# A change to a kernel

A Trainium2 kernel in raw Bass. Each change is traced through the code before it is run; then its result is given, and at the end why.

## The kernel

This version passes the check below. Parts that the changes do not touch are left out, as marked.

~~~python
from contextlib import ExitStack
import concourse.bass as bass
from concourse import mybir
N, D = 10000, 1024
E = 5000
HID, H = 256, 4
HD = HID // H
NE, EH = 8, 64
P, J = 125, 4
G = P * J
NG = N // G
KD = D // 128
KH = HID // 128
MF = NE * EH // 128
HALF = 512
# ... lines 16 to 19 left out
CB = 4
# ... lines 21 to 27 stand in the diff
MAPW = 100
HV = HID + H
FAR = -1.0e38
PAIRS = NE * NE
CAP = 10240
# ... lines 33 to 42 stand in the diff
ALU = mybir.AluOpType
ACT = mybir.ActivationFunctionType
AX = mybir.AxisListType
def wait(engine, sem, value):
    if isinstance(value, int) and value <= 0:
        return
    engine.wait_ge(sem, value)
def build(nc, x, src, dst, rms_w, w_down, wl, wr, att, w_up, tok, w1, b1, w2, b2, w3, b3, out):
    ctx = ExitStack()
    with ctx:
        origin = (nc.sbuf_base + 31) // 32 * 32
        def put(name, shape, dt, at):
            return nc.alloc_sbuf_tensor_at(name, shape, dt, offset=origin + at)
        def run_of(at, *items):
            made = []
            for name, shape, dt in items:
                made.append(put(name, shape, dt, at))
                size = 2 if dt == BF16 else 4
                for n in shape[1:]:
                    size *= n
                at += (size + 31) // 32 * 32
            return (*made, at)
        def sem(name):
            return ctx.enter_context(nc.semaphore(name))
        psum = ctx.enter_context(nc.psum_tensor("psum", [128, 8 * HALF], F32))
        bank = [psum[:, HALF * i:HALF * (i + 1)] for i in range(8)]
        table = nc.dram_tensor("node_table", [TABLE, 2 * HID], F32)
        where_from = nc.dram_tensor("where_from", [N, 1], I32)
        rows_x1 = nc.dram_tensor("rows_x1", [N, ROW], F32)
        lists = nc.dram_tensor("lists", [(PAIRS + 1) * CAP, 1], I32)
        (att_bc, stat, mv, var, rstd, nbias, tok_st, tok_c, s0, sig, neg_half, pos_half, rmsw, tie, pair_mask,
         tri, not_before, ones, base, bcap, summing, m2_hi, m2_lo, from_idx, tok_id, score, rank, sel, slot,
         t_col, dup_mask, dup_rest, scat_idx, row_of_edge, idx_now, row_now, atb) = run_of(
# ... lines 76 to 82 left out
            ("bcap", [P, PAIRS], F32), ("summing", [128, NE], F32), ("m2_hi", [128, KH, NE], F32R),
            ("m2_lo", [128, KH, NE], F32R), ("from_idx", [P, NG, J], I32), ("tok_id", [P, NG, J], I32),
            ("score", [P, J, NE], F32), ("rank", [P, J, NE], F32), ("sel", [P, J, NE], F32),
# ... lines 86 to 92 stand in the diff
            ("dst_col", [P + 1, NC], F32), ("dst_next_col", [P, NC], F32), ("src_idx", [P, NC], I32),
            ("dst_idx", [P, NC], I32), ("trash", [P, 1], F32),
# ... lines 95 to 97 left out
        (beats, ties, onehot, steps, slot_f, edges_end) = run_of(
            atb,
            ("beats", [P, J, NE, NE], F32), ("ties", [P, J, NE, NE], F32), ("onehot", [P, 2, J, PAIRS], F32R),
            ("steps", [P, J, PAIRS], F32), ("slot_f", [P, J], F32))
        (gl1, h1_hi, h1_lo, gl2, h2_hi, h2_lo, sel_st, routed_end) = run_of(
            0,
            ("gl1", [128, TT], F32), ("h1_hi", [128, TT], F32R), ("h1_lo", [128, TT], F32R),
# ... lines 105 to 115 stand in the diff
            ("w1_tab", [128, NE, 2, KD, EH], F32R))
# ... lines 117 to 124 stand in the diff
            ("axt_hi", [128, 4, G], F32R), ("axt_lo", [128, 4, G], F32R),
            ("ht_hi", [128, 2, KH, G], F32R), ("ht_lo", [128, 2, KH, G], F32R),
            ("trow", [P, 2, J * 2 * HID], F32),
            ("wd_hi", [128, KD, HID], F32R), ("wd_lo", [128, KD, HID], F32R),
            ("wlr_hi", [128, KH, 2 * HID], F32R), ("wlr_lo", [128, KH, 2 * HID], F32R))
        wd_raw = put("wd_raw", [128, KD, HID], F32, a_end - 2 * KH * 2 * HID * 4 - KD * HID * 4)
        wlr_raw = put("wlr_raw", [128, KH, 2 * HID], F32, a_end - KH * 2 * HID * 4)
# ... lines 132 to 149 left out
        (smat, tot, rden, lsb, carry, _) = run_of(
            at4,
            ("smat", [P + 1, 2, CB, P], F32), ("tot", [P, CB, H], F32),
# ... lines 153 to 175 stand in the diff
        a_xn, a_tp, a_hi, a_lo, a_mm = sem("a_xn"), sem("a_tp"), sem("a_hi"), sem("a_lo"), sem("a_mm")
# ... lines 177 to 186 left out
        wd_split, wlr_split, b_flags = sem("wd_split"), sem("wlr_split"), sem("b_flags")
# ... lines 188 to 193 left out
        tok_centred, sent_put, consts_v = sem("tok_centred"), sem("sent_put"), sem("consts_v")
# ... lines 195 to 221 stand in the diff
        t_half = table[:, :].rearrange("n (a d) -> (n a) d", a=2)
        t_edge = t_half[2 * N:2 * N + E, :].rearrange("(p c) d -> p c d", p=P)
# ... lines 224 to 226 left out
        UP, T_C, SC, RK = bank[0:4], bank[4:6], bank[6], bank[7]
# ... lines 228 to 234 stand in the diff
                "p (k c d) -> p k c d", k=2, c=CG)
        WP0, WPIECES = 4, 2 * KH + KD
# ... lines 237 to 250 left out
        def pairs(engine, body, peeled=1):
# ... lines 252 to 261 left out
        def _(sp):
# ... lines 263 to 328 left out
            with sp.Fori(0, NB // 2) as i:
                for par in range(2):
# ... lines 331 to 350 stand in the diff
                                 ).then_inc(x1_put[b], 16)
            for g in range(NG):
                if 1 <= g and g + 2 < NG:
# ... lines 354 to 402 stand in the diff
            pool.memset(tok_st[:, :, :].bitcast(F32), 0.0)
            pool.memset(ident[:, :], 0.0).then_inc(consts, 1)
# ... lines 405 to 407 left out
            pool.memset(neg_half[:, :], -0.5).then_inc(setup_p, 1)
# ... lines 409 to 441 left out
            def rstd_a(g, par):
                pool.wait_ge(a_var, g + 1)
                pool.tensor_tensor(rstd[:, par, :], var[:, par, :], neg_half[:, :], ALU.pow).then_inc(a_rstd, 1)
                pool.tensor_tensor(sig[:, bass.ds(g, 1), :].rearrange("p a j -> p (a j)"), var[:, par, :],
                                   pos_half[:, :], ALU.pow).then_inc(a_sig, 1)
            def body(g, par):
                if has(g, 2):
                    rstd_a(g + 2, par)
                if isinstance(g, int) and g == 0:
# ... lines 451 to 461 stand in the diff
                        in_=row_now[:, q:q + 1], in_offset=None, bounds_check=N - 1, oob_is_err=False
# ... lines 463 to 469 stand in the diff
            for par in range(2):
                pool.wait_ge(t_stored[par], T_STORED[par])
            pool.wait_ge(setup_v, 9)
            for b in range(NBG):
# ... lines 474 to 477 left out
                for q in range(CG):
                    c = CG * b + q
                    pool.indirect_dma_start(
                        out=xls[0:P, c, 0:HID], out_offset=None, in_=t_half[0:2 * N, :],
                        in_offset=bass.IndirectOffsetOnAxis(ap=src_idx[:, c:c + 1], axis=0)
                    ).then_inc(gathered[t], 16)
                    pool.indirect_dma_start(
                        out=td[:, t, q, :], out_offset=None, in_=table[0:N, :],
                        in_offset=bass.IndirectOffsetOnAxis(ap=dst_idx[:, c:c + 1], axis=0)
                    ).then_inc(gathered[t], 16)
# ... lines 488 to 503 stand in the diff
                pool.wait_ge(c_slot, g + 1)
                if g == 0:
                    pool.wait_ge(sent_put, 16 * ((PAIRS + 1) * CAP // (128 * SENT)))
                for j in range(J):
# ... lines 508 to 518 stand in the diff
            gather_rows(0)
            gather_rows(1)
# ... lines 521 to 560 stand in the diff
        @block.scalar
        def _(act):
            def norm(g, par, j):
                act.wait_ge(a_nb, g + 1)
                wait(act, a_tp, KD * (g - 1))
                act.activation(axn[:, par, j, :], ax[:, par, D * j:D * (j + 1)], ACT.Identity,
                               bias=nbias[:, par, j:j + 1], scale=rstd[:, par, j:j + 1]).then_inc(a_xn, 1)
# ... lines 568 to 608 left out
            act.activation(tok_st[:, :, 0:NE], tok_t, ACT.Copy).then_inc(tok_split, 1)
            for j in range(J):
                norm(0, 0, j)
# ... lines 612 to 618 stand in the diff
# ... lines 619 to 622 left out
                for rows in (slice(0, SPLIT), slice(SPLIT, P)):
                    act.dma_start(t_g[NG - 1, rows, columns], trow[rows, 1, columns]).then_inc(t_stored[1], 16)
            def split_piece(b):
                if b == WP0:
                    act.wait_ge(raw_wc, 16 * (1 + KD))
                hi, _, raw = weight_piece(b - WP0)
# ... lines 629 to 646 left out
            with act.Fori(0, NB) as b:
                for q in range(CB):
                    for h in range(H):
                        piece = xld[:, bass.ds(CB * b + q, 1), HD * h:HD * (h + 1)].rearrange("p c d -> p (c d)")
                        last = act.activation(piece, piece, ACT.Copy,
                                              scale=pexp[:, 1, h, bass.ds(CB * b + q, 1)])
                last.then_inc(b_self, 1)
            def split_agg(g):
                for m in range(KH):
# ... lines 656 to 685 stand in the diff
                                   scale=xb[:, b, s, D:D + 1]).then_inc(r_xn, 1)
            def high_r(t, q):
                act.wait_ge(r_tp, 4 * t + q + 1)
                wait(act, r_h1, 4 * (t - 1) + q + 1)
                act.activation(xt_hi[:, 2 * q:2 * q + 2, :].rearrange("p k n -> p (k n)"), T_R[q % 2], ACT.Copy
                               ).then_inc(r_hi, 1)
# ... lines 692 to 698 left out
            def gelu_2(t, pair):
# ... lines 700 to 704 left out
                act.activation(h2_hi[:, t % 2, :], gl2[:, :], ACT.Copy).then_inc(r_h2hi, 1)
# ... lines 706 to 709 left out
            def choose(t, pair):
                wait(act, r_y, 4 * (t - 1))
                act.activation(sel_st[:, t % 2, :],
                               sel_t[:, :, :].rearrange("p i j -> p (i j)")[:, bass.ds(pair, 1)].broadcast_to([128, 128]),
# ... lines 714 to 736 stand in the diff
                j, n = piece // 2, piece % 2
                dve.bn_stats(stat[:, j, 6 * n:6 * n + 6],
                             src_tile[:, HALF * n:HALF * (n + 1)]).then_inc(done, 1)
            def moments(g, par, bn_sem, aggr_sem, var_sem, scale, shift):
                dve.wait_ge(bn_sem, 8 * (g + 1))
                dve.sem_inc(turns, 1)
                for j in range(J):
                    last = dve.bn_aggr(mv[:, par, j, :], stat[:, j, :])
                last.then_inc(aggr_sem, 1)
                dve.wait_ge(aggr_sem, g + 1)
                dve.tensor_scalar(var[:, par, :], mv[:, par, :, 1], scale, shift, ALU.mult, ALU.add
                                  ).then_inc(var_sem, 1)
# ... lines 749 to 1015 left out
            def finish(b, par):
# ... lines 1017 to 1030 left out
                dve.tensor_tensor(by_head, by_head, rden[:, :, :].unsqueeze(3).broadcast_to([P, CB, H, HD]),
                                  ALU.mult).then_inc(b_out, 1)
# ... lines 1033 to 1039 left out
            for par in range(2):
# ... lines 1041 to 1070 stand in the diff
            def sum_score(g):
                dve.wait_ge(c_scm, g + 1)
                dve.tensor_tensor(score[:, :, :], s0[:, g, :, :], SC[0:P, 0:J * NE].rearrange("p (j e) -> p j e", j=J),
                                  ALU.add).then_inc(c_score, 1)
# ... lines 1075 to 1089 left out
            def pick(g):
                dve.wait_ge(c_route, 7 * g + 5)
                dve.tensor_scalar(sel[:, :, :], rank[:, :, :], 2.0, None, ALU.is_lt).then_inc(c_route, 1)
# ... lines 1093 to 1106 left out
            def slots(g):
                dve.wait_ge(c_prod, 2 * g + 1)
                dve.tensor_reduce(slot_f[:, :], steps[:, :, :], AX.X, ALU.add).then_inc(c_prod, 1)
            def slot_numbers(g):
                dve.wait_ge(c_prod, 2 * g + 2)
                wait(dve, list_put[g % 2], 16 * J * (g // 2))
                dve.tensor_copy(slot[:, g % 2, :], slot_f[:, :]).then_inc(c_slot, 1)
            for m in range(KH):
                low_agg(0, m)
# ... lines 1116 to 1146 stand in the diff
            slot_numbers(NG - 1)
# ... lines 1148 to 1150 left out
            dve.tensor_tensor(count, ranks[:, 0, :], bcap[:, :], ALU.subtract).then_inc(r_col, 1)
            dve.wait_ge(r_col, 1)
            dve.tensor_scalar(tiles_of.bitcast(I32), count, float(TT - 1), None, ALU.add).then_inc(r_col, 1)
# ... lines 1154 to 1185 left out
            def low_r(t, q):
                dve.wait_ge(r_hi, 4 * t + q + 1)
                dve.tensor_tensor(xt_lo[:, 2 * q:2 * q + 2, :].rearrange("p k n -> p (k n)"), T_R[q % 2],
                                  xt_hi[:, 2 * q:2 * q + 2, :].rearrange("p k n -> p (k n)").bitcast(F32),
                                  ALU.subtract).then_inc(r_lo, 1)
# ... lines 1191 to 1199 left out
            def result(t, u):
# ... lines 1201 to 1203 left out
                dve.scalar_tensor_tensor(piece, Y[u], 0.5, piece, ALU.mult, ALU.add).then_inc(r_res, 1)
            def first_of(t):
                return dve.value_load(tile_tab[0:1, 1, t:t + 1], min_val=0, max_val=SLOTS - 1)
            def second_of(t):
                return dve.value_load(tile_tab[0:1, 2, t:t + 1], min_val=0, max_val=SLOTS - 1)
            def stage_w1(t, a, e):
                wait(dve, r_h1, 4 * (t - 1))
                dve.tensor_copy(
                    st_w1[:, t % 2, :, :, EH * a:EH * (a + 1)].rearrange("p v k h -> p (v k) h"),
# ... lines 1213 to 1232 stand in the diff
                more = t + 1 < NT
                low_r(t, 2)
                low_r(t, 3)
# ... lines 1236 to 1256 stand in the diff
        def _(pe):
# ... lines 1258 to 1261 left out
            def small_setup():
                pe.wait_ge(setup_v, 3)
# ... lines 1264 to 1289 left out
            def left_right(g, par, j):
                if j == 0:
# ... lines 1292 to 1298 stand in the diff
                    last = product(X_A[j % 2][0:P, :], (ht_hi[:, par, m, rows], ht_lo[:, par, m, rows]),
                                   (wlr_hi[:, m, :], wlr_lo[:, m, :]), m == 0, m == KH - 1)
                last.then_inc(a_lr, 1)
            def body(g, par):
                for k in range(KD):
                    if k + 2 < KD:
                        turn(g, par, k + 2)
                    pe.wait_ge(a_lo, KD * g + k + 1)
# ... lines 1307 to 1418 left out
            with pe.Fori(1, NB // 2) as i:
# ... lines 1420 to 1430 stand in the diff
                pe.wait_ge(c_alo, KH * (g + 1))
                wait(pe, c_score, g)
                for j in range(J):
                    rows = slice(P * j, P * (j + 1))
# ... lines 1435 to 1492 left out
            def turn_r(t, q):
                wait(pe, r_lo, 4 * t + q - 1)
                if q == 0:
                    pe.wait_ge(r_xn, NS * (t + 1))
                for k in range(2):
                    for s in range(NS):
                        last = pe.transpose(T_R[q % 2][:, TT * k + 128 * s:TT * k + 128 * (s + 1)],
                                            xn[s][:, 128 * (2 * q + k):128 * (2 * q + k + 1)], ident[:, :])
                last.then_inc(r_tp, 1)
            def hidden1(t, q):
                pe.wait_ge(r_lo, 4 * t + q + 1)
                if q == 0:
                    pe.wait_ge(r_w1, 2 * (t + 1))
# ... lines 1506 to 1510 left out
            def hidden2(t):
                pe.wait_ge(r_w2, t + 1)
# ... lines 1513 to 1553 stand in the diff
# ... lines 1554 to 1568 left out
~~~

## The check

Each version is built for the chip and then run in the instruction-level simulator with its race detector on. The run must end, and the outputs must be finite and agree with the reference within bounds. A version can fail by a data race, a semaphore race, a deadlock, NaN or inf, wrong values, a read of memory that it has not written, or a refusal by the build. The simulator fills memory that was never written with NaN and refuses most reads of bytes that still belong to an earlier tile.

## Change 1, to the kernel above

~~~diff
--- before.py
+++ after.py
@@ -21,7 +21,6 @@
 NB = NC // CB
 SPLIT = 112
 LN_EPS, RMS_EPS = 1e-5, 1e-6
-ROOT_D = 32
 SLOPE = 0.2
 TABLE = N + E // 2
 CPG = NC // NG
@@ -33,10 +32,10 @@
 TT = 256
 NS = TT // 128
 NT = (N + NE * (NE - 1) // 2 * (TT - 1)) // TT
-NX, NI = 4, 8
+NX, NI, AHEAD = 8, 16, 5
+NOLD, NR, N3 = 4, 4, 3
 ROW = D + 8
 SLOTS = NE - 1
-BUNDLE = 2 * D + 2 * 128
 LAST_PAIR = (NE - 2) * NE + NE - 1
 SENT = 520
 F32, F32R, BF16, I32 = mybir.dt.float32, mybir.dt.float32r, mybir.dt.bfloat16, mybir.dt.int32
@@ -86,7 +85,6 @@
             ("slot", [P, 2, J], I32), ("t_col", [P, 1], F32), ("dup_mask", [2 * NE, 1], F32),
             ("dup_rest", [2 * NE, 1], F32), ("scat_idx", [P, NC], I32), ("row_of_edge", [P, NC], I32),
             ("idx_now", [P, J], I32), ("row_now", [P, CPG], I32))
-        squares = put("squares", [P, D], F32, HID * 4 + J * 12 * 4 + 2 * J * 2 * 4 + 3 * 2 * J * 4)
         (dst_col, dst_next_col, src_idx, dst_idx, trash, last_of_chunk, eq_last, earlier,
          pe_pair, pexp, flags, through, chunk_flags, at0) = run_of(
             atb,
@@ -105,11 +103,12 @@
             ("gl2", [128, TT], F32), ("h2_hi", [128, 2, TT], F32R), ("h2_lo", [128, 2, TT], F32R),
             ("sel_st", [128, 2, 128], F32R))
         xn1, xn_end = run_of(routed_end, ("xn1", [128, D], F32))
-        (ident, b3_hl, sel_t, b1p, b2p, b_raw, tile_tab, idx_in, at1) = run_of(
+        idx_in = put("idx_in", [128, NI, NS], I32, edges_end)
+        (ident, b3_hl, sel_t, b1p, b2p, b_raw, tile_tab, at1) = run_of(
             at0,
             ("ident", [128, 128], F32), ("b3_hl", [128, D], F32R), ("sel_t", [128, NE, NE], F32),
             ("b1p", [128, NE, NE], F32), ("b2p", [128, NE, NE], F32), ("b_raw", [128, 2, NE], F32),
-            ("tile_tab", [1, 4, NT], I32), ("idx_in", [128, NI, NS], I32))
+            ("tile_tab", [1, 4, NT], I32))
         wup_hi, wup_lo, w1_tab, at2 = run_of(
             at1,
             ("wup_hi", [128, KH, D], F32R), ("wup_lo", [128, KH, D], F32R),
@@ -117,8 +116,8 @@
         wup_raw = put("wup_raw", [128, KH, D], F32, at1 + KH * D * 4)
         w1_raw = put("w1_raw", [128, NE, 2, KD, EH], F32, at1 + 2 * KH * D * 4)
         xt_hi, xt_lo, _ = run_of(at1, ("xt_hi", [128, KD, TT], F32R), ("xt_lo", [128, KD, TT], F32R))
-        experts, at3 = run_of(at2, ("experts", [128, SLOTS, BUNDLE], F32R))
-        experts_raw = put("experts_raw", [128, SLOTS, BUNDLE], F32, at2)
+        w2_tab, at3 = run_of(at2, ("w2_tab", [128, SLOTS, 2 * EH], F32R))
+        w2_raw = put("w2_raw", [128, SLOTS, 2 * EH], F32, at2)
         (ax, axn, axt_hi, axt_lo, ht_hi, ht_lo, trow, wd_hi, wd_lo, wlr_hi, wlr_lo, a_end) = run_of(
             at2,
             ("ax", [P, 2, J * D], F32), ("axn", [P, 2, J, D], F32),
@@ -153,23 +152,23 @@
             ("rden", [P, CB, H], F32), ("lsb", [NC, HV], F32), ("carry", [NC, HV], F32))
         (cx1, cx2, agg, aggt_hi, aggt_lo, c_end) = run_of(
             at3,
-            ("cx1", [P, J, ROW], F32), ("cx2", [P, J, ROW], F32), ("agg", [P, J, HID], F32),
+            ("cx1", [P, J, ROW], F32), ("cx2", [P, J, ROW], F32), ("agg", [P, 2, J, HID], F32),
             ("aggt_hi", [128, 2, KH, G], F32R), ("aggt_lo", [128, 2, KH, G], F32R))
         at_cx0 = (nc.sbuf_usable_end - origin - J * ROW * 4) // 32 * 32
         cx = [put("cx0", [P, J, ROW], F32, at_cx0), cx1, cx2]
-        xb, st_w1, st_half, xn0, r_end = run_of(
+        xb, xn0, w3_raw, st_w1, st_w2, st_w3, r_end = run_of(
             at3,
-            ("xb", [128, NX, NS, ROW], F32), ("st_w1", [128, 2, 2, KD, 128], F32R),
-            ("st_half", [128, 2, BUNDLE], F32R), ("xn0", [128, D], F32))
-        tail = put("tail", [128, NX * NS * ROW], F32, at3)
+            ("xb", [128, NX, NS, ROW], F32), ("xn0", [128, D], F32), ("w3_raw", [128, N3, D], F32),
+            ("st_w1", [128, 2, 2, KD, 128], F32R), ("st_w2", [128, 2, 2, 128], F32R), ("st_w3", [128, N3, 2, D], F32R))
+        tail = put("tail", [128, NOLD * NS * ROW], F32, at3)
         xn = [xn0, xn1]
-        assert c_end <= at_cx0 and edges_end <= at0 and xn_end <= at0, (c_end, at_cx0, edges_end, xn_end, at0)
+        assert c_end <= at_cx0 and edges_end + NI * NS * 4 <= at0 and xn_end <= at0, (c_end, at_cx0, edges_end, xn_end, at0)
         assert origin + max(a_end, b_end, r_end) <= nc.sbuf_usable_end, (a_end, b_end, r_end, nc.sbuf_usable_end - origin)
         consts = sem("consts")
         raw_idx, raw_small, raw_wa, raw_wlr, raw_wc = (
             sem("raw_idx"), sem("raw_small"), sem("raw_wa"), sem("raw_wlr"), sem("raw_wc"))
-        raw_dst_row, raw_w3 = sem("raw_dst_row"), sem("raw_w3")
-        setup_v, setup_t, setup_s, setup_p = sem("setup_v"), sem("setup_t"), sem("setup_s"), sem("setup_p")
+        raw_dst_row, raw_w2 = sem("raw_dst_row"), sem("raw_w2")
+        setup_v, setup_t, setup_p = sem("setup_v"), sem("setup_t"), sem("setup_p")
         first_loaded = [sem(f"first_loaded{j}") for j in range(J)]
         ax_loaded = [sem("ax_loaded0"), sem("ax_loaded1")]
         a_bn, a_aggr, a_var, a_rstd, a_nb = sem("a_bn"), sem("a_aggr"), sem("a_var"), sem("a_rstd"), sem("a_nb")
@@ -195,27 +194,28 @@
         wupt_tp, wupt_cp, m2_mm, m2_split = sem("wupt_tp"), sem("wupt_cp"), sem("m2_mm"), sem("m2_split")
         cx_loaded = [sem(f"cx_loaded{b}") for b in range(3)]
         x1_put = [sem(f"x1_put{b}") for b in range(3)]
-        agg_loaded, list_put = sem("agg_loaded"), [sem("list_put0"), sem("list_put1")]
+        agg_loaded = [sem("agg_loaded0"), sem("agg_loaded1")]
+        list_put = [sem("list_put0"), sem("list_put1")]
         cleared = sem("cleared")
         c_atp, c_ahi, c_alo, c_scm, c_up, c_upv = (
             sem("c_atp"), sem("c_ahi"), sem("c_alo"), sem("c_scm"), sem("c_up"), sem("c_upv"))
-        c_mean, c_var, c_rstd, c_nb = sem("c_mean"), sem("c_var"), sem("c_rstd"), sem("c_nb")
+        c_bn, c_aggr, c_var, c_rstd, c_nb = sem("c_bn"), sem("c_aggr"), sem("c_var"), sem("c_rstd"), sem("c_nb")
         c_score, c_route, c_oh = sem("c_score"), sem("c_route"), sem("c_oh")
         c_rk1, c_prod, c_rk2, c_slot = sem("c_rk1"), sem("c_prod"), sem("c_rk2"), sem("c_slot")
-        half_hi, half_lo = sem("half_hi"), sem("half_lo")
-        turns, turns_p = sem("turns"), sem("turns_p")
+        w2_hi, w2_lo = sem("w2_hi"), sem("w2_lo")
+        turns = sem("turns")
         r_col, r_row, r_tab = sem("r_col"), sem("r_row"), sem("r_tab")
-        idx_loaded = [sem(f"idx_loaded{b}") for b in range(NX)]
+        idx_loaded = [sem(f"idx_loaded{b}") for b in range(2)]
         r_clear = sem("r_clear")
-        rows_in = [sem(f"rows_in{b}") for b in range(NX)]
-        rows_out = [sem(f"rows_out{b}") for b in range(NX)]
+        rows_in = [sem(f"rows_in{b}") for b in range(NR)]
+        rows_out = [sem(f"rows_out{b}") for b in range(NR)]
         r_xn, r_tp, r_hi, r_lo, r_h1, r_g1, r_h1hi, r_h1lo = (
             sem("r_xn"), sem("r_tp"), sem("r_hi"), sem("r_lo"), sem("r_h1"), sem("r_g1"), sem("r_h1hi"),
             sem("r_h1lo"))
         r_h2, r_g2, r_h2hi, r_h2lo, r_y, r_res = (
             sem("r_h2"), sem("r_g2"), sem("r_h2hi"), sem("r_h2lo"), sem("r_y"), sem("r_res"))
-        r_w1, r_w2, r_w3, r_sel = sem("r_w1"), sem("r_w2"), sem("r_w3"), sem("r_sel")
-        w2_up, w3_up = sem("w2_up"), sem("w3_up")
+        r_w1, r_w2, r_w3hi, r_w3lo, r_sel = sem("r_w1"), sem("r_w2"), sem("r_w3hi"), sem("r_w3lo"), sem("r_sel")
+        w2_up, w3_in = sem("w2_up"), sem("w3_in")
         x_g = x.rearrange("(g p j) d -> g p (j d)", p=P, j=J)
         out_g = out.rearrange("(g p j) d -> g p (j d)", p=P, j=J)
         t_g = table[0:N, :].rearrange("(g p j) d -> g p (j d)", p=P, j=J)
@@ -228,7 +228,8 @@
         T_R, H1, H2, Y = bank[0:2], bank[2], bank[3], bank[4:8]
         ranks = RK[0:P, 0:J * PAIRS].rearrange("p (j b) -> p j b", j=J)
         x1_g = rows_x1[:, :].rearrange("(g p j) d -> g p (j d)", p=P, j=J)
-        HALF_PARTS = [(slice(0, D), slice(D, 2 * D)), (slice(2 * D, 2 * D + 128), slice(2 * D + 128, BUNDLE))]
+        def w2_part(t, a):
+            return st_w2[EH * a:EH * (a + 1), t % 2, :, EH * a:EH * (a + 1)]
         S0 = 3
         def messages(par):
             return psum[0:P, 2 * CG * HID * par:2 * CG * HID * (par + 1)].rearrange(
@@ -331,20 +332,13 @@
                     store_rows(2 * i + par, par)
             for par in range(2):
                 sp.wait_ge(rows_stored[par], 16 * (NB // 2))
-            sp.wait_ge(cleared, 2)
+            sp.wait_ge(cleared, 1)
             load_cx(1)
             load_cx(2)
-            sp.wait_ge(cleared, 1)
-            def load_half(s):
-                for a in range(2):
-                    rows = slice(EH * a, EH * (a + 1))
-                    sp.dma_start(experts_raw[rows, s, D:2 * D], w3[s + a]).then_inc(raw_w3, 16)
-                    sp.dma_start(experts_raw[rows, s, 2 * D + 128 + EH * a:2 * D + 128 + EH * (a + 1)], w2[s + a]
-                                 ).then_inc(raw_w3, 16)
             def store_x1(g):
                 sp.wait_ge(c_nb, g + 1)
                 if g < 3:
-                    sp.wait_ge(cleared, 3)
+                    sp.wait_ge(cleared, 2)
                 b = g % 3
                 for rows in (slice(0, SPLIT), slice(SPLIT, P)):
                     sp.dma_start(x1_g[g, rows, :], cx[b][rows, :, :].rearrange("p j d -> p (j d)")
@@ -354,49 +348,57 @@
                     sp.wait_ge(x1_put[(g - 1) % 3], 32 * ((g - 1) // 3 + 1))
                     load_cx(g + 2)
                 store_x1(g)
-                if 0 <= g - 1 < SLOTS:
-                    load_half(g - 1)
+                if g == 1:
+                    for a in range(2):
+                        sp.dma_start(w2_raw[EH * a:EH * (a + 1), :, EH:2 * EH],
+                                     w2[a:a + SLOTS].rearrange("e h k -> h e k")).then_inc(raw_w2, 16)
             def load_list(t):
                 off = sp.value_load(tile_tab[0:1, 0, t:t + 1], min_val=0, max_val=(PAIRS + 1) * CAP - TT)
-                wait(sp, rows_out[t % NX], 32 * (t // NX - 1))
-                wait(sp, idx_loaded[t % NX], 16 * (t // NX))
+                if t >= NI:
+                    sp.wait_ge(rows_out[(t - NI) % NR], 32 * ((t - NI) // NR + 1))
+                wait(sp, idx_loaded[t % 2], 16 * (t // 2))
                 sp.dma_start(idx_in[:, t % NI, :],
                              lists[bass.ds(off, TT), :].rearrange("(p s) a -> p (s a)", s=NS)
-                             ).then_inc(idx_loaded[t % NX], 16)
+                             ).then_inc(idx_loaded[t % 2], 16)
             def upper_w2(t):
                 slot = sp.value_load(tile_tab[0:1, 2, t:t + 1], min_val=0, max_val=SLOTS - 1)
                 wait(sp, r_h2, t - 1)
                 wait(sp, w2_up, 16 * t)
-                sp.dma_start(st_half[EH:2 * EH, t % 2, 2 * D:BUNDLE].bitcast(F32),
-                             experts[EH:2 * EH, bass.ds(slot, 1), 2 * D:BUNDLE].rearrange("p a b -> p (a b)").bitcast(F32)
+                sp.dma_start(w2_part(t, 1).bitcast(F32),
+                             w2_tab[EH:2 * EH, bass.ds(slot, 1), :].rearrange("p a (v k) -> p (a v) k", v=2).bitcast(F32)
                              ).then_inc(w2_up, 16)
-            def upper_w3(t):
-                slot = sp.value_load(tile_tab[0:1, 2, t:t + 1], min_val=0, max_val=SLOTS - 1)
-                wait(sp, r_y, 4 * (t - 1))
-                wait(sp, w3_up, 16 * t)
-                sp.dma_start(st_half[EH:2 * EH, t % 2, 0:2 * D].bitcast(F32),
-                             experts[EH:2 * EH, bass.ds(slot, 1), 0:2 * D].rearrange("p a b -> p (a b)").bitcast(F32)
-                             ).then_inc(w3_up, 16)
+            def load_w3(t):
+                for a in range(2):
+                    slot = sp.value_load(tile_tab[0:1, 1 + a, t:t + 1], min_val=0, max_val=SLOTS - 1)
+                    if a == 0:
+                        wait(sp, r_w3lo, t - N3 + 1)
+                        wait(sp, w3_in, 32 * t)
+                    sp.dma_start(w3_raw[EH * a:EH * (a + 1), t % N3, :],
+                                 w3[bass.ds(slot + a, 1), :, :].rearrange("e h n -> (e h) n")).then_inc(w3_in, 16)
             sp.wait_ge(r_tab, 1)
             for par in range(2):
                 sp.wait_ge(list_put[par], 16 * J * (NG // 2))
-            load_list(0)
-            load_list(1)
-            sp.wait_ge(half_lo, 2 * SLOTS)
-            sp.wait_ge(x1_put[0], 32 * ((NG + 2) // 3))
+            for t in range(AHEAD):
+                load_list(t)
+            for b in range(3):
+                sp.wait_ge(x1_put[b], 32 * ((NG - b + 2) // 3))
+            load_w3(0)
+            load_w3(1)
+            sp.wait_ge(w2_lo, 1)
+            sp.wait_ge(cleared, 3)
             upper_w2(0)
-            upper_w3(0)
-            load_list(2)
-            load_list(3)
+            load_w3(2)
+            load_list(AHEAD)
+            load_list(AHEAD + 1)
             for t in range(NT):
                 if t + 1 < NT:
                     upper_w2(t + 1)
-                if t >= 1:
-                    upper_w3(t)
-                if t + 4 < NT:
-                    load_list(t + 4)
-            for b in range(NX):
-                sp.wait_ge(rows_out[b], 32 * ((NT - b + NX - 1) // NX))
+                if t + N3 < NT:
+                    load_w3(t + N3)
+                if t + AHEAD + 2 < NT:
+                    load_list(t + AHEAD + 2)
+            for b in range(NR):
+                sp.wait_ge(rows_out[b], 32 * ((NT - b + NR - 1) // NR))
         @block.gpsimd
         def _(pool):
             pool.memset(idx_rows[:, :, :], -1)
@@ -451,11 +453,11 @@
                     late_consts()
                     pool.wait_ge(setup_v, 9)
                 pool.wait_ge(map_put, 16 * (CPG * g + 1))
-                pool.sem_inc(turns_p, 1)
+                pool.sem_inc(turns, 1)
                 pool.tensor_copy(idx_now[:, 0:CPG], scat_idx[:, bass.ds(CPG * g, CPG)])
                 pool.tensor_copy(row_now[:, :], row_of_edge[:, bass.ds(CPG * g, CPG)]).then_inc(map_copied, 1)
                 pool.wait_ge(map_copied, g + 1)
-                pool.sem_inc(turns_p, 1)
+                pool.sem_inc(turns, 1)
                 for q in range(CPG):
                     pool.indirect_dma_start(
                         out=where_from[:, :], out_offset=bass.IndirectOffsetOnAxis(ap=idx_now[:, q:q + 1], axis=0),
@@ -463,7 +465,7 @@
                     ).then_inc(map_put, 16)
             rstd_a(0, 0)
             rstd_a(1, 1)
-            pool.wait_ge(setup_s, 1)
+            pool.wait_ge(wlr_split, 1)
             pool.tensor_tensor(wlr_lo[:, :, :], wlr_raw[:, :, :], wlr_hi[:, :, :].bitcast(F32), ALU.subtract
                                ).then_inc(wlr_split, 1)
             pairs(pool, body)
@@ -488,16 +490,14 @@
             pool.wait_ge(m2_mm, 1)
             pool.memset(zmat[:, :, :], 0.0).then_inc(b_zsel, 1)
             def gather_rows(g):
-                wait(pool, c_atp, KH * g)
+                wait(pool, c_atp, KH * (g - 1))
                 for j in range(J):
                     pool.indirect_dma_start(
-                        out=agg[:, j, :], out_offset=None, in_=t_half,
+                        out=agg[:, g % 2, j, :], out_offset=None, in_=t_half,
                         in_offset=bass.IndirectOffsetOnAxis(ap=from_idx[:, g, j:j + 1], axis=0)
-                    ).then_inc(agg_loaded, 16)
+                    ).then_inc(agg_loaded[g % 2], 16)
             def rstd_c(g):
-                pool.wait_ge(c_var, J * (g + 1))
-                pool.tensor_scalar(var[:, g % 2, :], var[:, g % 2, :], LN_EPS, None, ALU.add).then_inc(c_rstd, 1)
-                pool.wait_ge(c_rstd, 2 * g + 1)
+                pool.wait_ge(c_var, g + 1)
                 pool.tensor_tensor(cx[g % 3][:, :, D], var[:, g % 2, :], neg_half[:, :], ALU.pow
                                    ).then_inc(c_rstd, 1)
             def enlist(g):
@@ -508,11 +508,10 @@
                     pool.indirect_dma_start(
                         out=lists[:, :], out_offset=bass.IndirectOffsetOnAxis(ap=slot[:, g % 2, j:j + 1], axis=0),
                         in_=tok_id[:, g, j:j + 1], in_offset=None).then_inc(list_put[g % 2], 16)
-            def lower_half(s):
-                for n, (hi, lo) in enumerate(HALF_PARTS):
-                    pool.wait_ge(half_hi, 2 * s + n + 1)
-                    pool.tensor_tensor(experts[:, s, lo], experts_raw[:, s, lo], experts[:, s, hi].bitcast(F32), ALU.subtract
-                                       ).then_inc(half_lo, 1)
+            def lower_w2_table():
+                pool.wait_ge(w2_hi, 1)
+                pool.tensor_tensor(w2_tab[:, :, EH:2 * EH], w2_raw[:, :, EH:2 * EH], w2_tab[:, :, 0:EH].bitcast(F32),
+                                   ALU.subtract).then_inc(w2_lo, 1)
             pool.wait_ge(map_loaded, 16)
             for par in range(2):
                 pool.wait_ge(rows_stored[par], 16 * (NB // 2))
@@ -521,40 +520,62 @@
             for g in range(NG):
                 if g >= 1:
                     rstd_c(g - 1)
-                    enlist(g - 1)
                 if g + 2 < NG:
                     gather_rows(g + 2)
-                if 0 <= g - S0 - SLOTS < SLOTS:
-                    lower_half(g - S0 - SLOTS)
+                if g >= 1:
+                    enlist(g - 1)
+                if g == S0 + 1:
+                    lower_w2_table()
             rstd_c(NG - 1)
             enlist(NG - 1)
+            def clear_rows(t):
+                pool.memset(xb[:, t % NX, :, D:D + 2], 0.0).then_inc(r_clear, 1)
             def take_rows(t):
-                b = t % NX
-                wait(pool, rows_out[b], 32 * (t // NX))
-                pool.memset(xb[:, b, :, D:D + 2], 0.0).then_inc(r_clear, 1)
-                pool.wait_ge(idx_loaded[t % NX], 16 * (t // NX + 1))
-                pool.wait_ge(r_clear, t + 1)
+                b = t % NR
+                if t >= NX:
+                    pool.wait_ge(rows_out[(t - NX) % NR], 32 * ((t - NX) // NR + 1))
+                wait(pool, rows_in[b], 32 * (t // NR))
+                pool.wait_ge(idx_loaded[t % 2], 16 * (t // 2 + 1))
+                if t < NOLD:
+                    pool.wait_ge(r_clear, t + 1)
+                elif t < NX:
+                    pool.wait_ge(cleared, 4)
+                else:
+                    pool.wait_ge(r_clear, NOLD + t - NX + 1)
                 for s in range(NS):
                     pool.indirect_dma_start(
-                        out=xb[:, b, s, :], out_offset=None, in_=rows_x1[:, :],
+                        out=xb[:, t % NX, s, :], out_offset=None, in_=rows_x1[:, :],
                         in_offset=bass.IndirectOffsetOnAxis(ap=idx_in[:, t % NI, s:s + 1], axis=0),
                         bounds_check=N - 1, oob_is_err=False).then_inc(rows_in[b], 16)
+            def lower_w3(t):
+                pool.wait_ge(r_w3hi, t + 1)
+                pool.tensor_tensor(st_w3[:, t % N3, 1, :], w3_raw[:, t % N3, :], st_w3[:, t % N3, 0, :].bitcast(F32),
+                                   ALU.subtract).then_inc(r_w3lo, 1)
             def put_rows(t):
-                b = t % NX
+                b = t % NR
                 pool.wait_ge(r_res, 4 * (t + 1))
+                if t + NX < NT:
+                    clear_rows(t + NX)
+                wait(pool, rows_out[b], 32 * (t // NR))
                 for s in range(NS):
                     pool.indirect_dma_start(
                         out=out[:, :],
                         out_offset=bass.IndirectOffsetOnAxis(ap=idx_in[:, t % NI, s:s + 1], axis=0),
-                        in_=xb[:, b, s, 0:D], in_offset=None, bounds_check=N - 1, oob_is_err=False
+                        in_=xb[:, t % NX, s, 0:D], in_offset=None, bounds_check=N - 1, oob_is_err=False
                     ).then_inc(rows_out[b], 16)
             for b in range(3):
                 pool.wait_ge(x1_put[b], 32 * ((NG - b + 2) // 3))
-            take_rows(0)
-            take_rows(1)
+            for t in range(NOLD):
+                clear_rows(t)
+            for t in range(AHEAD):
+                take_rows(t)
+                if t < 2:
+                    lower_w3(t)
             for t in range(NT):
-                if t + 2 < NT:
-                    take_rows(t + 2)
+                if t + AHEAD < NT:
+                    take_rows(t + AHEAD)
+                if 2 <= t:
+                    lower_w3(t)
                 if t >= 1:
                     put_rows(t - 1)
             put_rows(NT - 1)
@@ -612,7 +633,7 @@
             high(0, 0)
             high(0, 1)
             act.wait_ge(raw_wlr, 16 * 2)
-            act.activation(wlr_hi[:, :, :], wlr_raw[:, :, :], ACT.Copy).then_inc(setup_s, 1)
+            act.activation(wlr_hi[:, :, :], wlr_raw[:, :, :], ACT.Copy).then_inc(wlr_split, 1)
             pairs(act, body, 2)
             store_table(NG - 2, 0)
             for half in range(2):
@@ -656,30 +677,16 @@
                     act.wait_ge(c_atp, KH * g + m + 1)
                     wait(act, c_up, 8 * (g - 1))
                     act.activation(aggt_hi[:, g % 2, m, :], T_C[m][:, 0:G], ACT.Copy).then_inc(c_ahi, 1)
-            def upper_half(s):
-                for hi, lo in HALF_PARTS:
-                    act.activation(experts[:, s, hi], experts_raw[:, s, lo], ACT.Copy).then_inc(half_hi, 1)
-            def spread(g):
-                act.wait_ge(c_mean, g + 1)
-                wait(act, c_rstd, 2 * (g - 1))
-                for j in range(J):
-                    wait(act, c_var, J * g + j)
-                    act.activation(squares[:, :], cx[g % 3][:, j, 0:D],
-                                   ACT.Square, bias=mv[:, g % 2, j, 1:2], scale=1.0 / ROOT_D,
-                                   accum_out=var[:, g % 2, j:j + 1]).then_inc(c_var, 1)
             split_agg(0)
             for g in range(NG):
                 if g + 1 < NG:
                     split_agg(g + 1)
-                spread(g)
-                if 0 <= g - S0 < SLOTS:
-                    if g == S0 + SLOTS - 1:
-                        act.wait_ge(raw_w3, 16 * 4 * SLOTS)
-                        for s in range(SLOTS):
-                            upper_half(s)
+                if g == S0:
+                    act.wait_ge(raw_w2, 16 * 2)
+                    act.activation(w2_tab[:, :, 0:EH], w2_raw[:, :, EH:2 * EH], ACT.Copy).then_inc(w2_hi, 1)
             def norm_r(t):
                 b = t % NX
-                act.wait_ge(rows_in[b], 32 * (t // NX + 1))
+                act.wait_ge(rows_in[t % NR], 32 * (t // NR + 1))
                 wait(act, r_tp, 4 * t)
                 for s in range(NS):
                     act.activation(xn[s][:, :], xb[:, b, s, 0:D], ACT.Identity, bias=xb[:, b, s, D + 1:D + 2],
@@ -714,23 +721,31 @@
                                ACT.Copy).then_inc(r_sel, 1)
             def pair_of(t):
                 return act.value_load(tile_tab[0:1, 3, t:t + 1], min_val=0, max_val=PAIRS - 1)
+            def upper_w3(t):
+                act.wait_ge(w3_in, 32 * (t + 1))
+                wait(act, r_y, 4 * (t - N3 + 1))
+                act.activation(st_w3[:, t % N3, 0, :], w3_raw[:, t % N3, :], ACT.Copy).then_inc(r_w3hi, 1)
             act.wait_ge(r_tab, 1)
-            act.wait_ge(x1_put[0], 32 * ((NG + 2) // 3))
+            for b in range(3):
+                act.wait_ge(x1_put[b], 32 * ((NG - b + 2) // 3))
+            upper_w3(0)
             norm_r(0)
             high_r(0, 0)
             high_r(0, 1)
             for t in range(NT):
-                pair = pair_of(t)
                 high_r(t, 2)
                 high_r(t, 3)
+                if t + 1 < NT:
+                    norm_r(t + 1)
+                pair = pair_of(t)
                 gelu_1(t, pair)
                 if t + 1 < NT:
-                    norm_r(t + 1)
+                    high_r(t + 1, 0)
+                    high_r(t + 1, 1)
                 gelu_2(t, pair)
                 choose(t, pair)
                 if t + 1 < NT:
-                    high_r(t + 1, 0)
-                    high_r(t + 1, 1)
+                    upper_w3(t + 1)
         @block.vector
         def _(dve):
             def bn(g, par, piece, src_tile, done):
@@ -1041,30 +1056,30 @@
                 finish(NB - 2 + par, par)
             for par in range(2):
                 dve.wait_ge(rows_stored[par], 16 * (NB // 2))
-            dve.memset(experts_raw[:, :, 2 * D + 128:BUNDLE], 0.0).then_inc(cleared, 1)
             dve.memset(tail[96:128, :], 0.0).then_inc(cleared, 1)
             dve.memset(cx[0][:, :, D + 2:ROW], 0.0)
-            dve.wait_ge(cleared, 2)
+            dve.wait_ge(cleared, 1)
             dve.memset(cx[1][:, :, D + 2:ROW], 0.0)
             dve.memset(cx[2][:, :, D + 2:ROW], 0.0).then_inc(cleared, 1)
             def low_agg(g, m):
                 dve.wait_ge(c_ahi, KH * g + m + 1)
                 dve.tensor_tensor(aggt_lo[:, g % 2, m, :], T_C[m][:, 0:G], aggt_hi[:, g % 2, m, :].bitcast(F32),
                                   ALU.subtract).then_inc(c_alo, 1)
-            def residual(g, j):
-                if j == 0:
+            def residual(g, u):
+                j, n = u // 2, u % 2
+                if u == 0:
                     dve.wait_ge(cx_loaded[g % 3], 32 * (g // 3 + 1))
-                dve.wait_ge(c_up, 8 * g + 2 * j + 2)
-                piece = cx[g % 3][:, j, 0:D]
-                dve.scalar_tensor_tensor(piece, psum[0:P, D * (j % 2):D * (j % 2 + 1)], 1.0, piece, ALU.mult, ALU.add,
-                                         accum_out=mv[:, g % 2, j, 0:1]).then_inc(c_upv, 2)
-            def means(g):
-                dve.wait_ge(c_upv, 8 * (g + 1))
-                dve.tensor_scalar(mv[:, g % 2, :, 1], mv[:, g % 2, :, 0], -1.0 / (ROOT_D * D), None, ALU.mult
-                                  ).then_inc(c_mean, 1)
+                dve.wait_ge(c_up, 8 * g + u + 1)
+                piece = cx[g % 3][:, j, HALF * n:HALF * (n + 1)]
+                dve.tensor_tensor(piece, piece, UP[u % 4][0:P, :], ALU.add).then_inc(c_upv, 1)
+            def bn_c(g, u):
+                if u == 0:
+                    wait(dve, c_aggr, g)
+                dve.wait_ge(c_upv, 8 * g + u + 1)
+                bn(g, g % 2, u, cx[g % 3][:, u // 2, :], c_bn)
             def bias_c(g):
-                dve.wait_ge(c_rstd, 2 * (g + 1))
-                dve.scalar_tensor_tensor(cx[g % 3][:, :, D + 1], mv[:, g % 2, :, 1], float(ROOT_D), cx[g % 3][:, :, D],
+                dve.wait_ge(c_rstd, g + 1)
+                dve.scalar_tensor_tensor(cx[g % 3][:, :, D + 1], mv[:, g % 2, :, 0], -1.0, cx[g % 3][:, :, D],
                                          ALU.mult, ALU.mult).then_inc(c_nb, 1)
             own = score[:, :, :].unsqueeze(3).broadcast_to([P, J, NE, NE])
             other = score[:, :, :].unsqueeze(2).broadcast_to([P, J, NE, NE])
@@ -1116,31 +1131,42 @@
             for g in range(NG):
                 more = g + 1 < NG
                 sum_score(g)
+                residual(g, 0)
                 greater(g)
+                residual(g, 1)
                 equal(g)
-                residual(g, 0)
+                if g >= 1:
+                    bias_c(g - 1)
+                bn_c(g, 0)
                 break_ties(g)
+                bn_c(g, 1)
+                residual(g, 2)
                 all_beats(g)
-                residual(g, 1)
+                residual(g, 3)
                 if g >= 1:
                     place(g - 1)
+                bn_c(g, 2)
                 rank_of(g)
                 if g >= 1:
                     slots(g - 1)
-                pick(g)
+                bn_c(g, 3)
                 if g >= 1:
                     slot_numbers(g - 1)
+                pick(g)
+                residual(g, 4)
                 both(g)
-                if g >= 1:
-                    bias_c(g - 1)
-                residual(g, 2)
                 if more:
                     low_agg(g + 1, 0)
+                residual(g, 5)
                 bucket(g)
                 if more:
                     low_agg(g + 1, 1)
-                residual(g, 3)
-                means(g)
+                for u in range(4, 6):
+                    bn_c(g, u)
+                for u in range(6, 8):
+                    residual(g, u)
+                    bn_c(g, u)
+                moments(g, g % 2, c_bn, c_aggr, c_var, 1.0, LN_EPS)
             place(NG - 1)
             bias_c(NG - 1)
             slots(NG - 1)
@@ -1213,20 +1239,20 @@
                     w1_tab[:, bass.ds(e + a, 1), :, :, :].rearrange("p e v k h -> p (e v k) h")).then_inc(r_w1, 1)
             def lower_w2(t, e):
                 wait(dve, r_h2, t - 1)
-                dve.tensor_copy(st_half[0:EH, t % 2, 2 * D:BUNDLE],
-                                experts[0:EH, bass.ds(e, 1), 2 * D:BUNDLE].rearrange("p a b -> p (a b)")).then_inc(r_w2, 1)
-            def lower_w3(t, e):
-                wait(dve, r_y, 4 * (t - 1))
-                dve.tensor_copy(st_half[0:EH, t % 2, 0:2 * D],
-                                experts[0:EH, bass.ds(e, 1), 0:2 * D].rearrange("p a b -> p (a b)")).then_inc(r_w3, 1)
+                dve.tensor_copy(w2_part(t, 0),
+                                w2_tab[0:EH, bass.ds(e, 1), :].rearrange("p a (v k) -> p (a v) k", v=2)
+                                ).then_inc(r_w2, 1)
+            for b in range(3):
+                dve.wait_ge(x1_put[b], 32 * ((NG - b + 2) // 3))
+            dve.memset(st_w2[:, :, :, :].bitcast(F32), 0.0).then_inc(cleared, 1)
+            dve.memset(xb[:, NOLD:NX, :, :], 0.0).then_inc(cleared, 1)
             dve.wait_ge(r_tab, 1)
             e = first_of(0)
             stage_w1(0, 0, e)
             stage_w1(0, 1, second_of(0))
-            dve.wait_ge(half_lo, 2 * SLOTS)
-            dve.wait_ge(x1_put[0], 32 * ((NG + 2) // 3))
+            dve.wait_ge(w2_lo, 1)
+            dve.wait_ge(cleared, 3)
             lower_w2(0, e)
-            lower_w3(0, e)
             low_r(0, 0)
             low_r(0, 1)
             for t in range(NT):
@@ -1236,21 +1262,19 @@
                 if more:
                     e = first_of(t + 1)
                     stage_w1(t + 1, 0, e)
+                    stage_w1(t + 1, 1, second_of(t + 1))
                 low_1(t)
-                if more:
-                    stage_w1(t + 1, 1, second_of(t + 1))
                 if t >= 1:
                     result(t - 1, 0)
                     result(t - 1, 1)
+                if more:
+                    lower_w2(t + 1, e)
+                    low_r(t + 1, 0)
+                    low_r(t + 1, 1)
                 low_2(t)
                 if t >= 1:
                     result(t - 1, 2)
                     result(t - 1, 3)
-                if more:
-                    lower_w2(t + 1, e)
-                    low_r(t + 1, 0)
-                    low_r(t + 1, 1)
-                    lower_w3(t + 1, e)
             for u in range(4):
                 result(NT - 1, u)
         @block.tensor
@@ -1292,7 +1316,7 @@
                     pe.wait_ge(a_hlo, KH * (g + 1))
                     if isinstance(g, int) and g == 0:
                         pe.wait_ge(setup_v, 9)
-                        pe.wait_ge(wlr_split, 1)
+                        pe.wait_ge(wlr_split, 2)
                 wait(pe, a_ev_s if j % 2 == 0 else a_ev_v, 2 * g + j // 2)
                 for m in range(KH):
                     rows = slice(P * j, P * (j + 1))
@@ -1420,11 +1444,11 @@
                 for par in range(2):
                     segment_sums(2 * i + par, par)
             def turn_agg(g):
-                pe.wait_ge(agg_loaded, 16 * J * (g + 1))
+                pe.wait_ge(agg_loaded[g % 2], 16 * J * (g // 2 + 1))
                 for m in range(KH):
                     wait(pe, c_alo, KH * (g - 1) + m + 1)
                     for j in range(J):
-                        last = pe.transpose(T_C[m][:, P * j:P * (j + 1)], agg[:, j, 128 * m:128 * (m + 1)],
+                        last = pe.transpose(T_C[m][:, P * j:P * (j + 1)], agg[:, g % 2, j, 128 * m:128 * (m + 1)],
                                             ident[0:P, 0:P])
                     last.then_inc(c_atp, 1)
             def scores(g):
@@ -1513,41 +1537,41 @@
                 pe.wait_ge(w2_up, 16 * (t + 1))
                 wait(pe, r_g2, t)
                 pe.wait_ge(r_h1lo, t + 1)
-                weights = st_half[:, t % 2, 2 * D:2 * D + 128], st_half[:, t % 2, 2 * D + 128:BUNDLE]
+                weights = st_w2[:, t % 2, 0, :], st_w2[:, t % 2, 1, :]
                 product(H2[:, 0:TT], weights, (h1_hi[:, :], h1_lo[:, :]), True, True).then_inc(r_h2, 1)
             def down(t, u):
                 s, n = u // 2, u % 2
                 if u == 0:
                     pe.wait_ge(r_sel, t + 1)
-                    pe.wait_ge(r_w3, t + 1)
-                    pe.wait_ge(w3_up, 16 * (t + 1))
+                    pe.wait_ge(r_w3hi, t + 1)
+                    pe.wait_ge(r_w3lo, t + 1)
                     pe.wait_ge(r_h2lo, t + 1)
                 wait(pe, r_res, 4 * (t - 1) + u + 1)
                 rows = slice(128 * s, 128 * (s + 1))
                 pe.matmul(Y[u], sel_st[:, t % 2, :], b3_hl[:, HALF * n:HALF * (n + 1)], start=True, stop=False,
                           skip_group_check=True)
                 product(Y[u], (h2_hi[:, t % 2, rows], h2_lo[:, t % 2, rows]),
-                        (st_half[:, t % 2, HALF * n:HALF * (n + 1)],
-                         st_half[:, t % 2, D + HALF * n:D + HALF * (n + 1)]), False, True).then_inc(r_y, 1)
+                        (st_w3[:, t % N3, 0, HALF * n:HALF * (n + 1)], st_w3[:, t % N3, 1, HALF * n:HALF * (n + 1)]),
+                        False, True).then_inc(r_y, 1)
             turn_r(0, 0)
             turn_r(0, 1)
             for t in range(NT):
+                turn_r(t, 2)
                 hidden1(t, 0)
-                turn_r(t, 2)
+                turn_r(t, 3)
                 hidden1(t, 1)
-                turn_r(t, 3)
                 hidden1(t, 2)
                 hidden1(t, 3)
                 if t >= 1:
                     down(t - 1, 0)
                     down(t - 1, 1)
+                if t + 1 < NT:
+                    turn_r(t + 1, 0)
+                    turn_r(t + 1, 1)
                 hidden2(t)
                 if t >= 1:
                     down(t - 1, 2)
                     down(t - 1, 3)
-                if t + 1 < NT:
-                    turn_r(t + 1, 0)
-                    turn_r(t + 1, 1)
             for u in range(4):
                 down(NT - 1, u)
 _INS = ["x", "src", "dst", "L0_gnn_rms_w", "L0_gnn_W_down", "L0_gnn_Wl", "L0_gnn_Wr", "L0_gnn_att", "L0_gnn_W_up",
~~~

### Trace

1. The hunks in order.
 - Constants: `NX, NI, AHEAD = 8, 16, 5`, `NOLD, NR, N3 = 4, 4, 3`; `ROOT_D`, `BUNDLE` and `squares` go.
 - Layout: `idx_in` moves to `edges_end`; `experts` shrinks to `w2_tab`; `agg` doubles; `xb` has 8 slots; `w3_raw`, `st_w2`, `st_w3` are new.
 - Semaphores: `turns` now serves Pool too, `wlr_split` counts 2, `agg_loaded`, `idx_loaded` are re-sized, `w2_hi`, `w2_lo`, `r_w3hi`, `r_w3lo`, `w3_in` are new.
 - SP: `load_half` gives way to one `w2` load and a streamed `load_w3`.
 - Pool: gather order, `rstd_c`, `clear_rows`, `take_rows`, `lower_w3`, `put_rows`.
 - ACT: `spread` goes, `upper_w3` comes, order changes.
 - DVE: per-bank `residual`, `bn_c`, `moments`, two memsets, order changes.
 - PE: agg parity, weights from `st_w2` and `st_w3`, order changes.

2. Space. Old routed region past `at3`: 33024+16384+18432+4096 = 71936. New: 66048+4096+12288+16384+2048+24576 = 125440. `at3` falls by 64512-3584 = 60928, plus 64 from `idx_in`. So `r_end` falls by 7488. `c_end` is `at3`+33024+8192+16000 = `at3`+57216, with `at3` much lower. Space closes.

3. Does `idx_in` overlap `xn1`? The assert checks only `at0`. `xn_end` is 9216+4096 = 13312. `edges_end` is `atb`+5152 (1024+1024+2048+1024+32). `atb` must reach 8160. Printed and implied sizes (`att_bc` through `nbias` 1376, `s0` near 2560, `tri` and `ones` near 512 each, lists, scores, tokens) give above 8300. Part of that list is left out, but the sum leans clear.

4. `tail` is `NOLD*NS*ROW*4` = 33024 bytes, exactly `cx1`+`cx2` and `xb` slots 0..3. Partitions 125..127 are zeroed by `tail[96:128]`, the rest hold x1 rows. Slots 4..7 lie over `agg` and `aggt`, and `dve.memset(xb[:, NOLD:NX...])` zeroes them on all partitions. Are PE readers finished? DVE has consumed `c_up` and `c_scm` of the last group, and `x1_put` is waited. Skipped gather rows therefore read written bytes.

5. `cleared`: `tail` gives 1, `cx` 2, `st_w2` 3, `xb` 4, all on DVE. SP waits 1, then 2 in `store_x1`, then 3 before `upper_w2(0)`; Pool waits 4 for tiles 4..7. DVE waits `cleared` 3 before `lower_w2`. Each value names the right write.

6. `w2_part`: for a=0, rows 0:64, columns 0:64, both halves, shape [64,2,64]; the source `p a (v k) -> p (a v) k` is [64,2,64]. Off-diagonal blocks are zero from the memset. The raw load writes [64,7,64] into columns 64:128; ACT writes columns 0:64, Pool turns 64:128 into the low part in place after `w2_hi`. SP loads at g=1, ACT converts at g=3, Pool at g=4. `w2_lo` 1 gates both consumers.

7. Normalisation. `bn_c` runs u=0..7, giving `c_bn` 8 per group; `moments` waits 8(g+1), aggregates, then writes var+eps. `c_var` rises once, Pool waits g+1, raises `c_rstd` once, and `bias_c` waits g+1 and computes -mean*rstd. Can `moments(g)` overwrite `var[g%2]` early? `bias_c(g-1)` in the same iteration waited `c_rstd` >= g, which covers `rstd_c(g-2)`. `stat` reuse is covered by `wait(dve, c_aggr, g)`, and `bn_c` waits `c_upv` for its own producer, so the same-engine read is fenced as the Trainium skill's VectorE page wants.

8. `c_upv` still totals 8 per group, now one per bank. The PE waits on it are left out. Residual u=4 is now before `both(g)`; the earlier order needed u=4 and 5 before `bucket(g)`, so PE does not need `bucket(g)` to issue them. An in-place add has one PSUM input, which is legal.

9. Pool and DVE in the C loop. Pool at g: `rstd_c(g-1)`, gather g+2 (waits `c_atp` 2(g+1)), then `enlist(g-1)` (waits `c_slot` g). DVE at g reaches `slot_numbers(g-1)` after `bias_c(g-1)`, whose `rstd_c(g-1)` precedes `enlist(g-1)`. PE `turn_agg(g+1)` needs a gather issued at Pool g-1. No cycle. Parity semaphores carry one gather set each, since `c_atp` of group g precedes gather g+2.

10. `turns` gains increments from two engines. No printed wait uses it. `wlr_split`: ACT gives 1, Pool waits 1 and itself gives the second, PE waits 2. Pool's own increment cannot meet its own earlier wait.

11. Routed start. SP: lists 0..4, w3 0 and 1, w2 0, w3 2, lists 5 and 6. Pool: `take_rows(0)`, `lower_w3(0)` on `r_w3hi` 1 from ACT's opening; `take_rows(1)`, `lower_w3(1)` on `r_w3hi` 2, issued by ACT at the end of t=0. ACT t=0 needs `norm_r(1)`, already supplied by `take_rows(1)`, and hidden2(0), which needs `w2_up` 16. PE `turn_r(1,0)` before `hidden2(0)` needs `r_xn` 4, given before `gelu_1(0)`. `low_r(1,0)` needs `high_r(1,0)`, after `gelu_1(0)`. It moves.

12. Middle trip, t=9. Pool `take_rows(14)`: slot 6, waits `rows_out[2]` 64 (tile 6, put in iteration 7), `rows_in[2]` 96, `idx_loaded[0]` 128, `r_clear` 4+14-8+1 = 11. `put_rows(6)` cleared tile 14, count 4+7 = 11. SP `load_list(16)` waits `rows_out[0]` 32, tile 0. `load_w3(12)` waits `r_w3lo` 10, freeing slot 0 of tile 9; SP can block until Pool's `lower_w3(9)` in this trip, which needs only `load_w3(9)` and list 14, both issued before. `upper_w3(12)` waits `r_y` 40, down(9) complete. Pool's low write inherits that through `r_w3hi`.

13. PSUM turn banks. `turn_r(t+1,0)` waits `r_lo` 4t+3, so `low_r(t,2)` has left `T_R[0]`. `turn_r(t,3)` waits 4t+2. `high_r(t+1,0)` waits `r_h1` 4t+1 before overwriting `xt_hi`. These hold before `hidden2(t)`.

14. Last trip. NT = 17140//256 = 66. `rows_out` counts are 17, 17, 16, 16 and `(66-b+3)//4` gives the same. Dynamic `slot + a` reaches 7 of 8 experts, in bounds. The two DMAs of `w3_in` are fully waited before the next pair, so the shared-semaphore warning on the DMA page is met; `rows_in` and `idx_loaded` also wait for the previous user.

15. Weighing. No printed place fails. What remains is the unseen `c_upv` wait, the hidden sizes behind `idx_in`, and the shared `turns`. The riskiest access is `take_rows` into the reused `xb` slot, closed by `pool.wait_ge(r_clear, NOLD + t - NX + 1)` with the `rows_out` wait. The forecast is a run to the end with agreeing values.

Verdict before the run: it passes the check (chance of passing: 82 in 100).

### Result

The version passed the check.

## Why change 1 passed

A near version failed with a data race:

~~~text
RaceCondition: Single-core race (core 0)
WRITE(agg_175) without proper synchronization with prior op WRITE(tail_185) which is DVE instruction #777, but this WRITE is only synchronized with DVE instructions through #776. The current op is SDMA packets on SWDGE queue 0 (qPoolDynamic) engines 8,9,10,11,12 (#121 on engine 0).
Prior Instruction I-12463 : DVE Memset wait:S[rows_stored1]>=80 out=[dt.float32@tail_185_set+1585152:[[16512, 32], [1, 16512]]] mode=Const constant=0  update:S[cleared]++1
[cut]
~~~

From that version to this one:

~~~diff
--- before.py
+++ after.py
@@ -34,6 +34,5 @@
 NT = (N + NE * (NE - 1) // 2 * (TT - 1)) // TT
 NX, NI, AHEAD = 8, 16, 5
-NR = 4
-N3 = 3
+NOLD, NR, N3 = 4, 4, 3
 ROW = D + 8
 SLOTS = NE - 1
@@ -162,5 +161,5 @@
             ("xb", [128, NX, NS, ROW], F32), ("xn0", [128, D], F32), ("w3_raw", [128, N3, D], F32),
             ("st_w1", [128, 2, 2, KD, 128], F32R), ("st_w2", [128, 2, 2, 128], F32R), ("st_w3", [128, N3, 2, D], F32R))
-        tail = put("tail", [128, NX * NS * ROW], F32, at3)
+        tail = put("tail", [128, NOLD * NS * ROW], F32, at3)
         xn = [xn0, xn1]
         assert c_end <= at_cx0 and edges_end + NI * NS * 4 <= at0 and xn_end <= at0, (c_end, at_cx0, edges_end, xn_end, at0)
@@ -538,5 +537,10 @@
                 wait(pool, rows_in[b], 32 * (t // NR))
                 pool.wait_ge(idx_loaded[t % 2], 16 * (t // 2 + 1))
-                pool.wait_ge(r_clear, t + 1)
+                if t < NOLD:
+                    pool.wait_ge(r_clear, t + 1)
+                elif t < NX:
+                    pool.wait_ge(cleared, 4)
+                else:
+                    pool.wait_ge(r_clear, NOLD + t - NX + 1)
                 for s in range(NS):
                     pool.indirect_dma_start(
@@ -562,5 +566,5 @@
             for b in range(3):
                 pool.wait_ge(x1_put[b], 32 * ((NG - b + 2) // 3))
-            for t in range(NX):
+            for t in range(NOLD):
                 clear_rows(t)
             for t in range(AHEAD):
@@ -1242,4 +1246,5 @@
                 dve.wait_ge(x1_put[b], 32 * ((NG - b + 2) // 3))
             dve.memset(st_w2[:, :, :, :].bitcast(F32), 0.0).then_inc(cleared, 1)
+            dve.memset(xb[:, NOLD:NX, :, :], 0.0).then_inc(cleared, 1)
             dve.wait_ge(r_tab, 1)
             e = first_of(0)
~~~

The easiest place to break is the old `tail` clear against the first gathers into `agg`. DVE issues `dve.memset(tail[96:128, :], 0.0)` once `rows_stored` is met. Pool, after `map_loaded` and the same `rows_stored` waits, issues `gather_rows(0)` and `gather_rows(1)`. Neither waits for `cleared`, so only disjoint bytes keep them safe.

`cx1` and `cx2` take 2 × 16512 = 33024 bytes from `at3`, and `agg` follows. With `NOLD * NS * ROW` the tail is 4·2·1032·4 = 33024 bytes and stops where `agg` starts. The near version used `NX`: 16512 elements, 66048 bytes, over `agg` and both `aggt` tensors. Its message names that pair: the WRITE to `agg_175` by SWDGE packets against the DVE Memset of `tail_185`, printed as `[[16512, 32], [1, 16512]]`, DVE being synchronised only through #776.

Slots 4 to 7 still need written bytes for skipped gather rows. `dve.memset(xb[:, NOLD:NX, :, :], 0.0)` supplies them late, after the C loop and the `x1_put` waits, when `agg` and `aggt` have been consumed. Tiles 4 to 7 wait `cleared` 4, the memset's own increment; later tiles wait `NOLD + t - NX + 1` on `r_clear`.

The deciding rule, that overlapping writes by a DMA and an engine need proper synchronization between them, comes from the message; the extents come from the code.

On a chip. No chip run of this version is shown, and a pass in the simulator leaves that open.

The trace in hindsight. The forecast was right. Step 4 decided it: it put `tail` at exactly `cx1`+`cx2` and found the readers of `agg` finished before the late memset. It did not say that the first gathers lack a `cleared` wait, which is why that extent matters. Step 12 is false in "needs only `load_w3(9)` and list 14": `lower_w3(9)` waits `r_w3hi` 10, so ACT's `upper_w3(9)`, which waits `r_y` 28, and `take_rows(14)` before it waits `rows_out[2]` 64. These are earlier work, so no cycle follows. Step 3 guessed sizes in left-out lines, and step 8 left the PE's `c_upv` wait open; the pass settles both for the simulator.

To carry over. When a ring buffer is enlarged over memory that an earlier phase uses, recompute the byte extent of every early clear sized by the ring's constant, and either clear the added slots after the earlier phase's last reader, with a wait that names that clear, or make that phase's first overlapping writes wait for the clear, as `load_cx(1)` and `load_cx(2)` do for `tail` here.
